# A change to a kernel

A Trainium2 kernel in raw Bass. Each change is traced through the code before it is run; then its result is given, and at the end why.

## The inputs

From the reference program:

~~~python
kernel_name = 'mk_macaron_d1_jaxref_r8_d968ab'
_drawn_inputs = setup_inputs
def setup_inputs(seed: int=0):
    np.random.seed(seed)
    _w = jnp.asarray
    def _L0_attn_setup():
        import jax, jax.numpy as jnp
        import numpy as np
        D_MODEL = 128
        N_HEADS = 4
        N_KV_HEADS = 2
        HEAD_DIM = D_MODEL // N_HEADS
        N_REP = N_HEADS // N_KV_HEADS
        EPS_RMS = 1e-06
        EPS_NORM = 1e-12
        def _rmsnorm(x, w):
            var = jnp.mean(jnp.square(x), axis=-1, keepdims=True)
            return x * jax.lax.rsqrt(var + EPS_RMS) * w
        def _l2norm(x):
            n = jnp.sqrt(jnp.sum(jnp.square(x), axis=-1, keepdims=True))
            return x / jnp.maximum(n, EPS_NORM)
        key = jax.random.key(seed)
        ks = jax.random.split(key, 8)
        B, L = (2, 512)
        s = 0.02
        return {'x': jax.random.normal(ks[0], (B, L, D_MODEL), dtype=jnp.float32), 'norm_w': jnp.ones((D_MODEL,), dtype=jnp.float32), 'Wq': jax.random.normal(ks[1], (D_MODEL, N_HEADS * HEAD_DIM), dtype=jnp.float32) * s, 'Wk': jax.random.normal(ks[2], (D_MODEL, N_KV_HEADS * HEAD_DIM), dtype=jnp.float32) * s, 'Wv': jax.random.normal(ks[3], (D_MODEL, N_KV_HEADS * HEAD_DIM), dtype=jnp.float32) * s, 'Wo': jax.random.normal(ks[4], (N_HEADS * HEAD_DIM, D_MODEL), dtype=jnp.float32) * s, 'gate': jnp.asarray(0.1, dtype=jnp.float32), 'log_temperature': jnp.asarray(np.log(10.0), dtype=jnp.float32)}
    _L0_attn_in = _L0_attn_setup()
    def _L0_ffn_setup():
        import jax, jax.numpy as jnp
        import numpy as np
        DIM = 128
        HIDDEN = 384
        SCALE = 1.0 / 127.0
        def _dequant(w_int, dtype):
            return w_int.astype(dtype) * jnp.asarray(SCALE, dtype)
        key = jax.random.key(seed)
        k_x, k_g, k_u, k_d = jax.random.split(key, 4)
        x = jax.random.normal(k_x, (4, 256, DIM), dtype=jnp.float32)
        w_gate = jax.random.randint(k_g, (HIDDEN, DIM), -127, 128, dtype=jnp.int32)
        w_up = jax.random.randint(k_u, (HIDDEN, DIM), -127, 128, dtype=jnp.int32)
        w_down = jax.random.randint(k_d, (DIM, HIDDEN), -127, 128, dtype=jnp.int32)
        return {'x': x, 'w_gate': w_gate, 'w_up': w_up, 'w_down': w_down}
    _L0_ffn_in = _L0_ffn_setup()
    _d = {'L0_attn_x': _L0_attn_in['x'], 'L0_attn_norm_w': _L0_attn_in['norm_w'], 'L0_attn_Wq': _L0_attn_in['Wq'], 'L0_attn_Wk': _L0_attn_in['Wk'], 'L0_attn_Wv': _L0_attn_in['Wv'], 'L0_attn_Wo': _L0_attn_in['Wo'], 'L0_attn_gate': _L0_attn_in['gate'], 'L0_attn_log_temperature': _L0_attn_in['log_temperature'], 'L0_ffn_w_gate': _L0_ffn_in['w_gate'], 'L0_ffn_w_up': _L0_ffn_in['w_up'], 'L0_ffn_w_down': _L0_ffn_in['w_down']}
    _x0 = _d['L0_attn_x']
    _d['L0_attn_x'] = jax.random.normal(jax.random.fold_in(jax.random.key(seed), 1), (8, 1024, 128), dtype=_x0.dtype)
    del _x0
    return _d
def setup_inputs(seed=0):
    import zlib
    import numpy as np
    out = dict(_drawn_inputs(seed))
    spreads = {'L0_attn_norm_w': (1.0, 0.6)}
    factors = {'L0_attn_Wq': 64.0, 'L0_attn_Wk': 64.0, 'L0_attn_Wv': 64.0, 'L0_attn_Wo': 64.0}
    for name, (base, spread) in spreads.items():
        noise = np.random.default_rng([zlib.crc32(name.encode()), seed]).standard_normal(out[name].shape)
        drawn = base * np.exp(spread * noise) if base else spread * noise
        out[name] = jnp.asarray(drawn.astype(out[name].dtype))
    for name, factor in factors.items():
        out[name] = (out[name] * factor).astype(out[name].dtype)
    return out
~~~

## The kernel

This version passes the check below. Parts that the changes do not touch are left out, as marked.

~~~python
import concourse.bass as bass
from concourse import mybir
from contextlib import ExitStack
dt = mybir.dt
ALU = mybir.AluOpType
ACT = mybir.ActivationFunctionType
AXX = mybir.AxisListType.X
def macaron_kernel(nc, x, norm_w, wq, wk, wv, wo, gate, log_temp, w_gate, w_up, w_down, out):
    f32, f16, bf16, i32 = dt.float32, dt.float16, dt.bfloat16, dt.int32
    P = 128
    B, L, D = x.shape
    HID = w_gate.shape[0]
    NJ = HID // P
    DQ, DK = wq.shape[1], wk.shape[1]
    HD = 32
    NH, NKV = DQ // HD, DK // HD
    NQK = NH + NKV
    TPC = 4
    CH = TPC * P
    NT = B * L // P
    NC = NT // TPC
    TPB = L // P
    QCS = L // CH
    LN_EPS, RMS_EPS, L2_MIN = 1e-5, 1e-6, 1e-12
    QSCALE = 64.0
    HOT = 32.0
# ... lines 27 to 30 left out
    with ctx:
        def sb(name, shape, d=f32):
            return ctx.enter_context(nc.sbuf_tensor(name, shape, d))
        def sem(name):
            return ctx.enter_context(nc.semaphore(name))
        X = sb("X", [P, NT, D])
        ident16 = sb("ident16", [P, P], f16)
        ident32 = sb("ident32", [P, P])
        causal = sb("causal", [P, P], bf16)
# ... lines 40 to 42 left out
        one = sb("one", [P, TPC])
# ... lines 44 to 51 left out
        NQKV = DQ + 2 * DK
# ... lines 53 to 60 left out
        hotflag = sb("hotflag", [1, 1], i32)
# ... lines 62 to 65 left out
        k_exp = sb("k_exp", [P, 1])
# ... lines 67 to 69 left out
        bns = sb("bns", [P, TPC, 6])
# ... lines 71 to 78 left out
        SG = sb("SG", [P, NJ, CH])
# ... lines 80 to 85 stand in the diff
        AXT = [sb(f"AXT{i}", [P, 2, CH], f16) for i in range(2)]
# ... lines 87 to 91 left out
        SS2 = sb("SS", [P, 2, TPC, NQK])
        R2 = sb("R", [P, 2, TPC, NQK])
        RT = sb("RT", [P, 2, TPC, NQK])
        SS = [SS2[:, i, :, :] for i in range(2)]
        R = [R2[:, i, :, :] for i in range(2)]
        QN = [sb(f"QN{i}", [P, TPC, NQK, HD]) for i in range(2)]
        ST = [sb(f"ST{i}", [P, NQK, TPC, 4, HD], f16) for i in range(2)]
        QKT = [sb(f"QKT{i}", [P, QCS, NQK, CH], f16) for i in range(2)]
# ... lines 100 to 109 left out
        ps = ctx.enter_context(nc.psum_tensor("ps", [P, 8, CH], f32))
        bank = [ps[:, 2 * i:2 * i + 2, :] for i in range(4)]
        G, U = ps[:, 0:NJ, :], ps[:, NJ:2 * NJ, :]
        XP = bank[3][:, 0, :]
        DN = bank[3][:, 1, :].rearrange("p (t d) -> p t d", t=TPC)
        SCORES = bank[0:2]
        PVD = bank[2][:, :, :]
# ... lines 117 to 124 stand in the diff
            "res", "out", "wd")]
        (a_stat, a_rstd, a_coef, a_xn, a_y, a_xh, a_xl, a_sq, a_ss, a_inv, a_qn, a_hi, a_h2, a_lo, a_full,
         a_free, a_cp, a_s, a_exp, a_pv, a_pvc, a_rd, a_on, a_oh, a_ol, a_mx, a_last) = [sem("a_" + n) for n in (
            "stat", "rstd", "coef", "xn", "y", "xh", "xl", "sq", "ss", "inv", "qn", "hi", "h2", "lo",
            "full", "free", "cp", "s", "exp", "pv", "pvc", "rd", "on", "oh", "ol", "mx", "last")]
        d_x, d_t, d_u = [[sem(f"{n}{i}") for i in range(2)] for n in ("d_x", "d_t", "d_u")]
        block = ctx.enter_context(nc.Block())
        def drive(eng, step, n, head, tail):
            for i in range(head):
                step(i, i)
            with eng.Fori(0, (n - head - tail) // 2) as it:
                for u in range(2):
# ... lines 137 to 159 stand in the diff
        def tile(c, t):
            if isinstance(c, int):
                return X[:, c * TPC + t, :]
            return X[:, bass.ds(c * TPC + t, 1), :].rearrange("p t d -> p (t d)")
        def o_norm(e, m, first=False):
# ... lines 165 to 172 left out
            e.activation(OH[:, :], ON[:, :], ACT.Copy).then_inc(a_oh, 1)
# ... lines 174 to 180 stand in the diff
                g = c + NC * ph
# ... lines 182 to 220 left out
            early = [[(op, 0) for op in stages], [(op, 1) for op in stages]]
            if ph:
                early = [[(op, c) for c in range(4) for op in stages], [(x_lo, 0)]]
# ... lines 224 to 226 left out
                return
# ... lines 228 to 235 stand in the diff
                if k >= 2 or ph:
                    e.wait_ge(s_xn, g - 1)
                e.tensor_tensor(RS[k % 2][:, :], MV[k % 2][:, :, 1], eps_ln[:, :], ALU.add)\
                    .then_inc(s_rstd, 1)
                e.tensor_tensor(NM[k % 2][:, :], MV[k % 2][:, :, 0], minus[:, :], ALU.mult)\
                    .then_inc(s_rstd, 1)
                e.wait_ge(s_rstd, 4 * g + 2)
                e.tensor_tensor(RS[k % 2][:, :], RS[k % 2][:, :], nhalf[:, 0:TPC], ALU.pow)\
                    .then_inc(s_rstd, 1)
                e.wait_ge(s_rstd, 4 * g + 3)
                e.tensor_tensor(NB[k % 2][:, :], NM[k % 2][:, :], RS[k % 2][:, :], ALU.mult)\
                    .then_inc(s_rstd, 1)
            def h_lo(k, c):
                e.wait_ge(s_hh, c + NC * ph + 1)
                e.tensor_tensor(HL[k % 2][:, :, :], H[k % 2][:, NW:, :], HH[k % 2][:, :, :],
                                ALU.subtract).then_inc(s_hl, 1)
            early = [[(rstd, 0), (rstd, 1)]]
            if ph:
                early += [[(rstd, 2), (rstd, 3)]]
            if when is not None:
# ... lines 256 to 263 stand in the diff
                if k >= 2 or ph:
                    e.wait_ge(s_xp, g - 1)
                for t in range(TPC):
                    i = e.activation(XN[k % 2][:, t, :], tile(c, t), ACT.Identity,
                                     bias=NB[k % 2][:, t:t + 1], scale=RS[k % 2][:, t:t + 1])
                i.then_inc(s_xn, 1)
            def x_hi(k, c):
                g = c + NC * ph
                e.wait_ge(s_xp, g + 1)
                if k >= 2 or ph:
                    e.wait_ge(s_up, g - 1)
                e.activation(XT[k % 2][:, 0, :], XP, ACT.Copy).then_inc(s_xh, 1)
            def silu(k, c):
# ... lines 277 to 281 left out
            def h_hi(k, c):
                e.wait_ge(s_h, c + NC * ph + 1)
                e.activation(HH[k % 2][:, :, :], H[k % 2][:, NW:, :], ACT.Copy).then_inc(s_hh, 1)
# ... lines 285 to 290 stand in the diff
            if when is not None:
# ... lines 292 to 300 stand in the diff
                if k >= 1 or ph:
# ... lines 302 to 312 left out
            def gate_(k, c):
# ... lines 314 to 349 left out
            def last_wo(k, c):
# ... lines 351 to 353 left out
            early = [(x_t, 0)]
            if ph:
                early += [(x_t, 1)]
            if when is not None:
# ... lines 358 to 364 stand in the diff
                    i_ = e.matmul(dst[:, t * P:(t + 1) * P], o_[:, t * P:(t + 1) * P],
                                  QKVO[:, wp, NQKV:], start=a == 0, stop=a == 2)
            return i_
        groups = [(qc, i) for qc in range(QCS) for i in range(TPC * (qc + 1))]
        NG = len(groups)
        G0 = TPC
# ... lines 371 to 376 stand in the diff
            return [("m", half, h, t, kb) for h in range(NH) for t in range(TPC)
                    for kb in range(half + 1)]
        def bank_uses(shift):
# ... lines 380 to 382 left out
            def uses_in(k, g):
# ... lines 384 to 386 left out
            seq = [(None, u) for u in planned(FIRST) + planned(LATE)] + \
                  [(k, u) for k in range(B) for g in range(NG) for u in uses_in(k, g)]
            reads = {a_cp: 0, a_free: 0}
            USE = {}
            for n, (k, u) in enumerate(seq):
                s = a_cp if u[0] == "qkv" else a_free
                reads[s] += 1
                USE[k, u] = (n, s, reads[s])
# ... lines 395 to 415 stand in the diff
                G = b * NG + g
# ... lines 417 to 421 left out
                for h in range(2):
                    o = SCORES[hp][:, h, 0:n]
                    i_ = e.matmul(o, QKT[k % 2][:, i // TPC, NH + hp, i % TPC * P:(i % TPC + 1) * P],
                                  QKT[k % 2][:, qc, 2 * hp + h, CH - n:CH], start=True, stop=True)
                if diag:
                    for h in range(2):
                        i_ = e.matmul(SCORES[hp][:, h, 0:P], ident16[:, :], causal[:, :], start=False,
                                      stop=True, skip_group_check=True)
                i_.then_inc(a_s, 1)
            def weigh(k, b, g):
# ... lines 432 to 438 left out
                done = i >= TPC * qc
# ... lines 440 to 445 left out
                for h in range(NH):
                    i_ = e.matmul(PVD[HD * h:HD * h + HD, 1, CH - n:CH], ones32[:, :],
                                  PT[g % 2][:, h, 0:n], start=i == 0, stop=done,
                                  skip_group_check=True)
                i_.then_inc(a_pv, 1)
# ... lines 451 to 458 stand in the diff
                    else:
                        await_read(e, pk, b + (pk - k), pu)
                if u[0] == "qkv":
                    half = u[1]
                    e.wait_ge(d_x[half], rb * 16 + 16)
# ... lines 464 to 470 stand in the diff
                    half, h, t, kb = u[1:]
                    if (h, t, kb) == (0, 0, 0):
# ... lines 473 to 495 stand in the diff
                        scores(k, b, g + 1, 0)
                        scores(k, b, g + 1, 1)
                    elif k + 1 < B:
                        scores(k + 1, b + 1, 0, 0)
                        scores(k + 1, b + 1, 0, 1)
                    weigh(k, b, g)
                    if k == 0 and g == 0:
                        for u in late:
                            use(None, None, u)
                    if k == B - 1 and g == 6:
                        await_read(e, B - 2, B - 2, ("wo", 0))
                        ffn_pe(e, 1, 0, 0)
                    for u in uses_in(k, g):
                        use(k, b, u)
            drive(e, step, B, 1, 3)
            for i in (1, 0):
# ... lines 512 to 518 stand in the diff
                for hp in range(2):
# ... lines 520 to 524 left out
            def x_hi(m, half):
                e.wait_ge(a_xn, m + 1)
                if m is not half:
                    e.wait_ge(d_x[half], (m - half) * 8)
                e.activation(AS[half][:, 0, :, :], AN[half][:, :, :], ACT.Copy).then_inc(a_xh, 1)
            def qkv_out(kk, m, k, b, half):
                for c in range(2):
                    src = await_full(e, k, b, ("qkv", half, c))
                    t0 = half * TPC + 2 * c
                    e.activation(V[kk % 2][:, t0:t0 + 2, :], src.rearrange("p (t n) -> p t n", t=2),
                                 ACT.Copy).then_inc(a_cp, 1)
                await_read(e, k, b, ("qkv", half, 1))
                t0 = half * TPC
                if not (isinstance(m, int) and m < 1):
                    e.wait_ge(a_ss, 2 * m - 1)
                e.activation(SQ[:, :, :], V[kk % 2][:, t0:t0 + TPC, 0:DQ + DK], ACT.Square)\
                    .then_inc(a_sq, 1)
            def stack_hi(m, half):
                e.wait_ge(a_qn, m + 1)
                if not (isinstance(m, int) and m < 2):
                    e.wait_ge((d_u if shift else d_t)[half], (m - half) * 8)
                e.activation(ST[half][:, :, :, 0, :].rearrange("p h t d -> p t h d"),
                             QN[half][:, :, :, :], ACT.Copy).then_inc(a_hi, 1)
            def pv_out(m, G, first=False):
                e.wait_ge(a_pv, G)
                if not first:
                    e.wait_ge(a_on, m)
# ... lines 552 to 563 stand in the diff
                m0 = 2 * (b + 1)
                for g in range(NG):
# ... lines 566 to 588 left out
                    if k + 2 < B and g in (9, 10):
                        x_hi(m0 + 2 + (g == 10), int(g == 10))
            drive(e, step, B, 1, 3)
# ... lines 592 to 597 stand in the diff
                e.tensor_tensor(rv[half][:, :], AMV[half][:, :, 1], eps_ln[:, :], ALU.add).then_inc(a_coef, 1)
                e.wait_ge(a_coef, 5 * m + 1)
                e.tensor_tensor(RMS[half][:, :], rv[half][:, :], eps_rms[:, :], ALU.mult).then_inc(a_coef, 1)
# ... lines 601 to 606 stand in the diff
                e.tensor_tensor(B1[half][:, :], rv[half][:, :], AMV[half][:, :, 0], ALU.mult).then_inc(a_coef, 1)
            def x_lo(m, half):
# ... lines 609 to 611 left out
            def stack_lo(m, half):
# ... lines 613 to 615 left out
                                ST[half][:, 0:NH, :, 0, :], ALU.subtract)
# ... lines 617 to 623 stand in the diff
            rstds(2, 0)
# ... lines 625 to 627 left out
            def step(k, b):
                m0 = 2 * (b + 1)
                nxt = k + 1 < B
                later = k + 2 < B
                if later:
                    rstds(m0 + 2, 0)
                if k >= 1:
                    o_lo(e, b * 2 - 1)
                if not nxt:
                    ffn_pool(e, 1, 0)
                    ffn_pool(e, 1, 1)
                if later:
                    rstds(m0 + 3, 1)
                if nxt:
                    stack_lo(m0, 0)
                    stack_lo(m0 + 1, 1)
                o_lo(e, b * 2)
                if later:
                    x_lo(m0 + 2, 0)
                    x_lo(m0 + 3, 1)
# ... lines 648 to 675 stand in the diff
                for t in range(TPC):
# ... lines 677 to 679 left out
            def sums(m, half):
                e.wait_ge(a_sq, m + 1)
                e.tensor_reduce(SS[half][:, :, :], SQ[:, :, :].rearrange("p t (h d) -> p t h d", d=HD),
                                AXX, ALU.add).then_inc(a_ss, 1)
# ... lines 684 to 706 stand in the diff
                e.tensor_tensor(
                    QN[half][:, :, :, :],
                    V[kk % 2][:, t0:t0 + TPC, 0:DQ + DK].rearrange("p t (h d) -> p t h d", d=HD),
                    R[half][:, :, :].unsqueeze(3).to_broadcast([P, TPC, NQK, HD]), ALU.mult)\
# ... lines 711 to 717 stand in the diff
            def rows(m, k, b, half):
# ... lines 719 to 733 left out
            def wo_out(k, b, u, c):
# ... lines 735 to 750 stand in the diff
                rows(half, None, None, half)
# ... lines 752 to 755 left out
            def step(k, b):
                m0 = (b + 1) * 2
# ... lines 758 to 765 left out
                if later:
                    stats(m0 + 3, m0 + 3, 1)
# ... lines 768 to 779 stand in the diff
                    stack_hi2(m0, 0)
# ... lines 781 to 791 left out
                if later:
                    add_norm(m0 + 2, m0 + 2, 0)
                    add_norm(m0 + 3, m0 + 3, 1)
# ... lines 795 to 814 stand in the diff
                            transpose=True).then_inc(done, 16)
            def qk(m):
# ... lines 817 to 820 left out
                stack(m, NQK, d_t[m % 2])
# ... lines 822 to 835 stand in the diff
            e.dma_start(X[:, 0:TPC, :], xt[:, 0:TPC, :]).then_inc(s_xin[0], 16)
            e.dma_start(w_int[:, 0:NJ, :], w_gate.rearrange("(j p) d -> p j d", p=P)).then_inc(s_w, 16)
            e.dma_start(w_int[:, NJ:2 * NJ, :], w_up.rearrange("(j p) d -> p j d", p=P))\
                .then_inc(s_w, 16)
            e.dma_start(w_int[:, 2 * NJ:3 * NJ, :], w_down.rearrange("d (j p) -> d j p", p=P))\
                .then_inc(s_w, 16)
            e.dma_start(X[:, TPC:2 * TPC, :], xt[:, TPC:2 * TPC, :]).then_inc(s_xin[1], 16)
            for c in range(2, NC):
# ... lines 844 to 851 stand in the diff
                    .then_inc(s_out, 16)
            e.wait_ge(s_out, NC * 16)
        @block.gpsimd
        def _(e):
# ... lines 856 to 872 left out
            e.affine_select(out=causal[:, :], in_=causal[:, :], compare_op=ALU.is_ge, fill=MASKED,
                            base=0, pattern=[[1, P]], channel_multiplier=-1).then_inc(s_const, 1)
            ffn_pool(e, 0, 0)
# ... lines 876 to 884 stand in the diff
        def _(e):
            e.dma_start(qkvo[:, 0:DQ], wq).then_inc(s_wo_in, 16)
            e.dma_start(qkvo[:, DQ:DQ + DK], wk).then_inc(s_wo_in, 16)
# ... lines 888 to 890 left out
            e.dma_start(gate_t[:, :], bass.AP(gate.tensor, 0, on_all)).then_inc(s_wo_in, 16)
            e.dma_start(lt_t[:, :], bass.AP(log_temp.tensor, 0, on_all)).then_inc(s_wo_in, 16)
# ... lines 893 to 898 stand in the diff
                lo, hi = 8 * r, min(8 * r + 8, 6 * NJ)
# ... lines 900 to 908 stand in the diff
            n = [0]
            def link(i):
                n[0] += 1
                i.then_inc(s_one, 1)
                e.wait_ge(s_one, n[0])
# ... lines 914 to 920 left out
            e.wait_ge(s_wo_in, 7 * 16)
            link(e.tensor_scalar(qkvo[:, 0:NQKV], qkvo[:, 0:NQKV], normw[:, 0:1], None, ALU.mult))
# ... lines 923 to 928 stand in the diff
            link(e.tensor_scalar(m4[:, 2:3].bitcast(i32), m4[:, 1:2].bitcast(i32), 0x7f800000, None,
# ... lines 930 to 951 left out
            e.wait_ge(s_wpe, 6)
# ... lines 953 to 958 stand in the diff
                link(e.tensor_tensor(QKVO[:, 1, :], qkvo[:, :], QKVO[:, 0, :], ALU.subtract))
                link(e.tensor_scalar(k_lim[:, :], ipw[:, 2:3], ipw[:, 2:3], None, ALU.mult))
# ... lines 961 to 977 stand in the diff
            e.wait_ge(s_const, 2)
            e.wait_ge(s_wprep, 1)
            e.matmul(bank[0][0:4, 0, 0:P], colmax[:, :], ident32[:, :], is_transpose=True,
                     start=True, stop=True).then_inc(s_wpe, 1)
# ... lines 982 to 987 stand in the diff
                dst = w_bank[r].bitcast(f16)
# ... lines 989 to 992 left out
            e.matmul(bank[1][0:1, 1, 0:P], lomax[:, :], ident32[:, :], is_transpose=True,
                     start=True, stop=True).then_inc(s_wpe, 1)
            ffn_pe(e, 0, 0, 0)
# ... lines 996 to 1010 stand in the diff
def kernel(**inputs):
# ... lines 1012 to 1016 left out
    for name in _INS:
# ... lines 1018 to 1021 left out
        args.append(nc.dram_tensor(f"in_{name}", a.shape, mybir.dt.from_np(a.dtype),
                                   kind="ExternalInput").ap())
    shape = arrays["in_L0_attn_x"].shape
    args.append(nc.dram_tensor("result", shape, mybir.dt.float32, kind="ExternalOutput").ap())
# ... lines 1026 to 1028 left out
~~~

## The check

Each version is built for the chip and then run in the instruction-level simulator with its race detector on. The run must end, and the outputs must be finite and agree with the reference within bounds. A version can fail by a data race, a semaphore race, a deadlock, NaN or inf, wrong values, a read of memory that it has not written, or a refusal by the build. The simulator fills memory that was never written with NaN and refuses most reads of bytes that still belong to an earlier tile.

## Change 1, to the kernel above

~~~diff
--- before.py
+++ after.py
@@ -80,6 +80,7 @@
         H = [sb(f"H{i}", [P, NJ, CH]) for i in range(2)]
         HH = [sb(f"HH{i}", [P, NJ - NW, CH], f16) for i in range(2)]
         HL = [sb(f"HL{i}", [P, NJ - NW, CH], f16) for i in range(2)]
+        abns = sb("abns", [P, TPC, 6])
         AMV = [sb(f"AMV{i}", [P, TPC, 2]) for i in range(2)]
         AN = [sb(f"AN{i}", [P, TPC, P]) for i in range(2)]
         AS = [sb(f"AS{i}", [P, 2, TPC, P], f16) for i in range(2)]
@@ -117,8 +118,8 @@
         MB = [bank[3][:, i, :] for i in range(2)]
         w_bank = [bank[2][:, 0, :], bank[2][:, 1, :], bank[0][:, 1, :]]
         s_xin = [sem(f"s_xin{i}") for i in range(2)]
-        (s_w, s_wo_in, s_one, s_wready, s_wprep, s_wt, s_wpe, s_kact, s_const) = [sem("s_" + n) for n in (
-            "w", "wo_in", "one", "wready", "wprep", "wt", "wpe", "kact", "const")]
+        (s_w, s_wo_in, s_one, s_wready, s_wprep, s_wt, s_wpe, s_kact, s_const, s_hot) = [sem("s_" + n) for n in (
+            "w", "wo_in", "one", "wready", "wprep", "wt", "wpe", "kact", "const", "hot")]
         (s_stat, s_rstd, s_xn, s_xp, s_xh, s_xl, s_gate, s_up, s_silu, s_h, s_hh, s_hl, s_dn,
          s_res, s_out, s_wd) = [sem("s_" + n) for n in (
             "stat", "rstd", "xn", "xp", "xh", "xl", "gate", "up", "silu", "h", "hh", "hl", "dn",
@@ -137,23 +138,26 @@
                     step(head + u, it * 2 + (head + u))
             for i in range(n - tail, n):
                 step(i, i)
-        def pipeline(eng, ops, early=(), after={}):
+        def pipeline(eng, ops, early=(), after={}, end=0):
             lo, hi = min(o for o, _ in ops), max(o for o, _ in ops)
             first = 2 - lo
-            first += (NC - hi - first) % 2
+            last = NC - hi - end
+            first += (last - first) % 2
             def step(k, c):
                 for off, op in ops:
                     if 0 <= k + off < NC and (op, k + off) not in early:
                         op(k + off, c + off)
-            for i in range(-hi, first):
-                step(i, i)
-            with eng.Fori(0, (NC - hi - first) // 2) as it:
-                for u in range(2):
-                    step(first + u, it * 2 + (first + u))
-            for i in range(NC - hi, NC - lo):
+            def single(i):
                 step(i, i)
                 if i in after:
                     after[i]()
+            for i in range(-hi, first):
+                single(i)
+            with eng.Fori(0, (last - first) // 2) as it:
+                for u in range(2):
+                    step(first + u, it * 2 + (first + u))
+            for i in range(last, NC - lo):
+                single(i)
         def tiles(c):
             return X[:, bass.ds(c * TPC, TPC), :] if not isinstance(c, int) else \
                 X[:, c * TPC:(c + 1) * TPC, :]
@@ -174,7 +178,7 @@
         def o_lo(e, m):
             e.wait_ge(a_oh, m + 1)
             e.tensor_tensor(OL[:, :], ON[:, :], OH[:, :], ALU.subtract).then_inc(a_ol, 1)
-        def ffn_dve(e, ph, when=None, after={}):
+        def ffn_dve(e, ph, when=None, after={}, end=0):
             def stats(k, c):
                 if ph == 0:
                     e.wait_ge(s_xin[k % 2], (c - k % 2) * 8 + 16)
@@ -228,8 +232,8 @@
             early = sum(early, [])
             pipeline(e, [(0, hidden), (2, x_lo), (1, last_o_norm), (5, stats), (5, sums_there),
                          (0, last_wo_out), (-1, residual), (5, aggregate)],
-                     early, after)
-        def ffn_pool(e, ph, when=None, after={}):
+                     early, after, end)
+        def ffn_pool(e, ph, when=None, after={}, end=0):
             def rstd(k, c):
                 g = c + NC * ph
                 e.wait_ge(s_stat, 2 * g + 2)
@@ -256,8 +260,8 @@
                 for op, c in early[when]:
                     op(c, c)
                 return
-            pipeline(e, [(4, rstd), (0, h_lo)], sum(early, []), after)
-        def ffn_act(e, ph, when=None, after={}):
+            pipeline(e, [(4, rstd), (0, h_lo)], sum(early, []), after, end)
+        def ffn_act(e, ph, when=None, after={}, project_out=None):
             def normalise(k, c):
                 g = c + NC * ph
                 e.wait_ge(s_rstd, 4 * g + 4)
@@ -285,6 +289,9 @@
             def last_o_hi(k, c):
                 if ph and k == 0:
                     o_hi(e, 2 * B - 1)
+            def first_out(k, c):
+                if ph == 0 and k == NC - 1:
+                    project_out()
             early = [(normalise, 0)]
             if ph:
                 early += [(normalise, 1), (x_hi, 0), (normalise, 2)]
@@ -292,9 +299,10 @@
                 op, c = early[when]
                 op(c, c)
                 return
-            pipeline(e, [(0, silu), (2, x_hi), (0, last_o_hi), (3, normalise), (0, h_hi)],
+            pipeline(e, [(0, silu), (2, x_hi), (0, last_o_hi), (3, normalise), (0, first_out),
+                         (0, h_hi)],
                      early, after)
-        def ffn_pe(e, ph, low, when=None):
+        def ffn_pe(e, ph, low, when=None, after={}):
             def x_t(k, c):
                 g = c + NC * ph
                 e.wait_ge(s_xn, g + 1)
@@ -358,7 +366,8 @@
                 op, c = early[when]
                 op(c, c)
                 return
-            pipeline(e, [(1, gate_), (-1, down), (1, up), (0, last_wo), (3, x_t)], early)
+            pipeline(e, [(1, gate_), (-1, down), (1, up), (0, last_wo), (3, x_t)], early,
+                     after)
         def project(e, dst):
             for t in range(TPC):
                 for a, (o_, wp) in enumerate([(OH, 0), (OL, 0), (OH, 1)]):
@@ -371,6 +380,7 @@
         USES = {0: [("qkv", 0, 0), ("qkv", 0, 1)], 1: [("qkv", 1, 0), ("qkv", 1, 1)],
                 3: [("wo", 1)], 8: [("rows", 0)], 10: [("wo", 0)], 11: [("rows", 1)]}
         MOVED = {0: [], 1: [], 3: USES[0], 4: USES[1]}
+        FIRST_BANKS = [XP] + [ps[:, i, :] for i in range(3)]
         FIRST = [("qkv", h, c) for h in range(2) for c in range(2)] + [("rows", 0)]
         LATE = [("rows", 1)]
         def row_uses(half):
@@ -395,21 +405,23 @@
             in_batch = [u for g in range(NG) for u in uses_in(1, g)]
             PER = {a_cp: sum(u[0] == "qkv" for u in in_batch),
                    a_free: sum(u[0] != "qkv" for u in in_batch), a_full: len(in_batch)}
+            def home(n):
+                return FIRST_BANKS[n] if n < 4 else MB[n % 2]
             def at_batch(s, k, b, v):
                 return v if k is None or isinstance(b, int) else v + (b - k) * PER[s]
             def await_full(e, k, b, u):
                 n = USE[k, u][0]
                 e.wait_ge(a_full, at_batch(a_full, k, b, n + 1))
-                return MB[n % 2]
+                return home(n)
             def await_read(e, k, b, u):
                 n, s, v = USE[k, u]
                 e.wait_ge(s, at_batch(s, k, b, v))
-            return uses_in, await_full, await_read, seq, USE
+            return uses_in, await_full, await_read, seq, USE, home
         def width(g):
             qc, i = groups[g]
             return CH - max(0, i - TPC * qc) * P
-        def att_pe(e, shift):
-            uses_in, _, await_read, seq, USE = bank_uses(shift)
+        def att_pe(e, shift, first_half=None):
+            uses_in, _, await_read, seq, USE, home = bank_uses(shift)
             def scores(k, b, g, hp):
                 qc, i = groups[g]
                 n = width(g)
@@ -451,8 +463,8 @@
             def use(k, b, u):
                 rb = 0 if k is None else b + 1 if u[0] != "wo" else b - u[1]
                 n = USE[k, u][0]
-                q = n % 2
-                if n >= 2:
+                dst = home(n)
+                if n >= 4:
                     pk, pu = seq[n - 2]
                     if k is None or isinstance(b, int):
                         await_read(e, pk, pk, pu)
@@ -464,7 +476,7 @@
                     for t in range(2):
                         tt = 2 * u[2] + t
                         for a, (xp, wp) in enumerate([(0, 0), (1, 0), (0, 1)]):
-                            i_ = e.matmul(MB[q][:, t * NQKV:(t + 1) * NQKV],
+                            i_ = e.matmul(dst[:, t * NQKV:(t + 1) * NQKV],
                                           AXT[half][:, xp, tt * P:(tt + 1) * P],
                                           QKVO[:, wp, 0:NQKV], start=a == 0, stop=a == 2)
                 elif u[0] == "m":
@@ -473,23 +485,33 @@
                         e.wait_ge(d_t[half], rb * 16 + 16)
                     kp = 0 if k is None else (k + 1) % 2
                     n_ = CH if kb < half else (t + 1) * P
-                    i_ = e.matmul(MB[q][:, 0:n_], QKT[kp][:, half, h, t * P:(t + 1) * P],
+                    i_ = e.matmul(dst[:, 0:n_], QKT[kp][:, half, h, t * P:(t + 1) * P],
                                   QKT[kp][:, kb, NH + h // 2, 0:n_], start=True, stop=True)
                     if kb == half:
-                        i_ = e.matmul(MB[q][:, t * P:(t + 1) * P], causal[:, :], ident16[:, :],
+                        i_ = e.matmul(dst[:, t * P:(t + 1) * P], causal[:, :], ident16[:, :],
                                       start=False, stop=True, skip_group_check=True)
                 else:
                     e.wait_ge(a_ol, rb * 2 + u[1] + 1)
                     if (k, u) == (B - 1, ("wo", 0)):
                         e.wait_ge(s_xl, NC + 1)
-                    i_ = project(e, MB[q])
+                    i_ = project(e, dst)
                 i_.then_inc(a_full, 1)
-            first = [u for k, u in seq if k is None and u[:2] != ("m", 1)]
-            late = [u for k, u in seq if k is None and u not in first]
-            for u in first:
-                use(None, None, u)
+            if first_half is not None:
+                e.wait_ge(s_silu, NC)
+                for c in range(2):
+                    use(None, None, ("qkv", first_half, c))
+                return
+            first = [u for k, u in seq if k is None and u[0] != "qkv" and u[:2] != ("m", 1)]
+            late = [u for k, u in seq if k is None and u[0] != "qkv" and u not in first]
+            e.wait_ge(a_cp, 4)
+            e.wait_ge(s_h, NC)
+            if shift:
+                e.wait_ge(s_res, NC)
+                for u in first:
+                    use(None, None, u)
             scores(0, 0, 0, 0)
             scores(0, 0, 0, 1)
+            e.wait_ge(s_res, NC)
             def step(k, b):
                 for g in range(NG):
                     if g + 1 < NG:
@@ -512,7 +534,7 @@
                 await_read(e, B - 1, B - 1, ("wo", i))
             ffn_pe(e, 1, 0, 1)
         def att_act(e, shift, first=None):
-            _, await_full, await_read, _, _ = bank_uses(shift)
+            _, await_full, await_read, _, _, _ = bank_uses(shift)
             def exps(k, b, g):
                 n = width(g)
                 G = b * NG + g
@@ -552,12 +574,14 @@
                 for i in range(2):
                     e.activation(PVS[:, i, :], PVD[:, i, :], ACT.Copy).then_inc(a_pvc, 1)
             if first is not None:
-                x_hi(first[1], first[1])
+                what, half = first
+                if what == "x_hi":
+                    x_hi(half, half)
+                elif what == "qkv_out":
+                    qkv_out(0, half, None, None, half)
+                else:
+                    stack_hi(half, half)
                 return
-            for half in range(2):
-                qkv_out(0, half, None, None, half)
-            stack_hi(0, 0)
-            stack_hi(1, 1)
             exps(0, 0, 0)
             HEAD = {5: 0, 6: 1, 7: 2, 9: 3}
             def step(k, b):
@@ -592,6 +616,9 @@
             pv_out(B * 2 - 1, B * NG)
         def att_pool(e, first=None):
             def rstds(m, half):
+                rstds_a(m, half)
+                rstds_b(m, half)
+            def rstds_a(m, half):
                 e.wait_ge(a_stat, 2 * m + 2)
                 if not (isinstance(m, int) and m < 2):
                     e.wait_ge(a_y, m - 1)
@@ -601,6 +628,7 @@
                 e.wait_ge(a_coef, 5 * m + 2)
                 e.tensor_tensor(RMS[half][:, :], RMS[half][:, :], AMV[half][:, :, 1], ALU.add)
                 e.tensor_tensor(rv[half][:, :], rv[half][:, :], nhalf[:, 0:TPC], ALU.pow).then_inc(a_coef, 1)
+            def rstds_b(m, half):
                 e.wait_ge(a_coef, 5 * m + 3)
                 e.tensor_tensor(RMS[half][:, :], RMS[half][:, :], nhalf[:, 0:TPC], ALU.pow).then_inc(a_rstd, 1)
                 e.tensor_tensor(A1[half][:, :], rv[half][:, :], one[:, :], ALU.add).then_inc(a_coef, 1)
@@ -617,7 +645,7 @@
                 e.tensor_tensor(ST[half][:, NH:NQK, :, 1, :], qn[:, NH:NQK, :, :],
                                 ST[half][:, NH:NQK, :, 0, :], ALU.subtract).then_inc(a_lo, 1)
             if first is not None:
-                {"rstds": rstds, "x_lo": x_lo}[first[0]](first[1], first[1])
+                {"rstds_a": rstds_a, "rstds_b": rstds_b, "x_lo": x_lo}[first[0]](first[1], first[1])
                 return
             stack_lo(0, 0)
             stack_lo(1, 1)
@@ -648,28 +676,29 @@
             drive(e, step, B, 1, 3)
             o_lo(e, B * 2 - 1)
         def att_dve(e, shift, first=None):
-            _, await_full, await_read, _, _ = bank_uses(shift)
+            _, await_full, await_read, _, _, _ = bank_uses(shift)
             def stats(m, c, half):
                 if not (isinstance(m, int) and m < 2):
                     e.wait_ge(a_coef, 5 * m - 5)
                 if not (isinstance(m, int) and m < 1):
                     e.wait_ge(a_stat, 2 * m)
                 for t in range(TPC):
-                    i = e.bn_stats(bns[:, t, :], tile(c, t))
+                    i = e.bn_stats(abns[:, t, :], tile(c, t))
                 i.then_inc(a_stat, 1)
                 e.wait_ge(a_stat, 2 * m + 1)
                 e.memset(bridge[:, :], 0.0)
                 for t in range(TPC):
-                    i = e.bn_aggr(AMV[half][:, t, :], bns[:, t, :])
+                    i = e.bn_aggr(AMV[half][:, t, :], abns[:, t, :])
                 i.then_inc(a_stat, 1)
-            def normalise(m, c, half):
+            def normalise(m, c, half, part=(0, TPC)):
                 e.wait_ge(a_rstd, m + 1)
                 if not (isinstance(m, int) and m < 2):
                     e.wait_ge(a_xl, m - 1)
-                for t in range(TPC):
+                for t in range(*part):
                     i = e.tensor_scalar(AN[half][:, t, :], tile(c, t), AMV[half][:, t, 0:1],
                                         RMS[half][:, t:t + 1], ALU.subtract, ALU.mult)
-                i.then_inc(a_xn, 1)
+                if part[1] == TPC:
+                    i.then_inc(a_xn, 1)
             def add_norm(m, c, half):
                 e.wait_ge(a_coef, 5 * m + 5)
                 e.wait_ge(a_xn, m + 1)
@@ -684,23 +713,20 @@
                 e.wait_ge(a_ss, 2 * m + 1)
                 e.tensor_scalar(SS[half][:, :, :], SS[half][:, :, :], 1.0 / (QSCALE * QSCALE), k_lim[:, 0:1],
                                 ALU.mult, ALU.max).then_inc(a_ss, 1)
-            def norms(b):
-                n = 10 * b
-                e.wait_ge(a_ss, 4 * b + 4)
-                e.tensor_scalar(R2[:, :, :, :].bitcast(i32), SS2[:, :, :, :].bitcast(i32), -0.5,
-                                float(0x5f3759df), ALU.mult, ALU.add).then_inc(a_inv, 1)
+            def norms(n, ss, lo, hi):
+                e.wait_ge(a_ss, ss)
+                S2, Y, T = SS2[:, lo:hi, :, :], R2[:, lo:hi, :, :], RT[:, lo:hi, :, :]
+                e.tensor_scalar(Y.bitcast(i32), S2.bitcast(i32), -0.5, float(0x5f3759df), ALU.mult,
+                                ALU.add).then_inc(a_inv, 1)
                 for r in range(3):
                     e.wait_ge(a_inv, n + 3 * r + 1)
-                    e.scalar_tensor_tensor(RT[:, :, :, :], R2[:, :, :, :], -0.5, SS2[:, :, :, :],
-                                           ALU.mult, ALU.mult).then_inc(a_inv, 1)
+                    e.scalar_tensor_tensor(T, Y, -0.5, S2, ALU.mult, ALU.mult).then_inc(a_inv, 1)
                     e.wait_ge(a_inv, n + 3 * r + 2)
-                    e.tensor_tensor(RT[:, :, :, :], RT[:, :, :, :], R2[:, :, :, :], ALU.mult)\
-                        .then_inc(a_inv, 1)
+                    e.tensor_tensor(T, T, Y, ALU.mult).then_inc(a_inv, 1)
                     e.wait_ge(a_inv, n + 3 * r + 3)
-                    e.scalar_tensor_tensor(R2[:, :, :, :], RT[:, :, :, :], 1.5, R2[:, :, :, :],
-                                           ALU.add, ALU.mult).then_inc(a_inv, 1)
-            def unit(kk, b, m, half):
-                e.wait_ge(a_inv, 10 * b + 10)
+                    e.scalar_tensor_tensor(Y, T, 1.5, Y, ALU.add, ALU.mult).then_inc(a_inv, 1)
+            def unit(kk, done, m, half):
+                e.wait_ge(a_inv, done)
                 if not (isinstance(m, int) and m < 2):
                     e.wait_ge(a_lo, m - 1)
                 t0 = half * TPC
@@ -711,7 +737,7 @@
                     .then_inc(a_qn, 1)
             def stack_hi2(m, half):
                 e.wait_ge(a_hi, m + 1)
-                if shift:
+                if shift and not (isinstance(m, int) and m < 2):
                     e.memset(ST[half][:, 0:NH, :, 3, 0:2], 0.0)
                 e.tensor_copy(ST[half][:, 0:NH, :, 1, :], ST[half][:, 0:NH, :, 0, :])
                 e.tensor_copy(ST[half][:, NH:NQK, :, 2, :], ST[half][:, NH:NQK, :, 0, :]).then_inc(a_h2, 1)
@@ -735,16 +761,20 @@
                 src = await_full(e, k, b, u).rearrange("p (t d) -> p t d", t=TPC)
                 e.scalar_tensor_tensor(tiles(c), src, k_wo[:, 0:1], tiles(c), ALU.mult, ALU.add)\
                     .then_inc(a_free, 1)
+            if first == "units":
+                sums(0, 0)
+                norms(0, 2, 0, 1)
+                unit(0, 10, 0, 0)
+                sums(1, 1)
+                stack_hi2(0, 0)
+                norms(10, 4, 1, 2)
+                unit(0, 20, 1, 1)
+                stack_hi2(1, 1)
+                return
             if first is not None:
-                {"stats": stats, "normalise": normalise, "add_norm": add_norm}[first[0]](
-                    first[1], first[1], first[1])
+                what, half, *part = first
+                {"stats": stats, "normalise": normalise, "add_norm": add_norm}[what](half, half, half, *part)
                 return
-            sums(0, 0)
-            sums(1, 1)
-            norms(0)
-            for half in range(2):
-                unit(0, 0, half, half)
-                stack_hi2(half, half)
             stats(2, 2, 0)
             stats(3, 3, 1)
             for half in range(2):
@@ -768,12 +798,12 @@
                 if nxt:
                     sums(m0, 0)
                     sums(m0 + 1, 1)
-                    norms(b + 1)
+                    norms(10 * b + 20, 4 * b + 8, 0, 2)
                 if k >= 1:
                     wo_out(k, b, ("wo", 1), b * 2 - 1)
                 if nxt:
-                    unit(k + 1, b + 1, m0, 0)
-                    unit(k + 1, b + 1, m0 + 1, 1)
+                    unit(k + 1, 10 * b + 30, m0, 0)
+                    unit(k + 1, 10 * b + 30, m0 + 1, 1)
                 if k == 0:
                     o_norm(e, b * 2, True)
                 if nxt:
@@ -795,20 +825,22 @@
                 if nxt:
                     rows(m0 + 1, k, b, 1)
             drive(e, step, B, 1, 3)
-        def by_heat(e, att):
-            hot = e.value_load(hotflag[0:1, 0:1], min_val=0, max_val=1)
+        def is_hot(e):
+            e.wait_ge(s_hot, 1)
+            return e.value_load(hotflag[0:1, 0:1], min_val=0, max_val=1)
+        def by_heat(e, att, hot):
             with e.If(hot > 0):
                 att(e, True)
             with e.Else():
                 att(e, False)
+        def turn_x(e, m):
+            e.wait_ge(a_xl, m + 1)
+            if m >= 2:
+                e.wait_ge(a_cp, 2 * m - 2)
+            e.dma_start(AXT[m % 2].rearrange("p s (t n) -> p (s t) n", n=P),
+                        AS[m % 2].rearrange("p s t n -> p (s t) n"), transpose=True)\
+                .then_inc(d_x[m % 2], 16)
         def turn(e, shift):
-            def x(m):
-                e.wait_ge(a_xl, m + 1)
-                if m >= 2:
-                    e.wait_ge(a_cp, 2 * m - 2)
-                e.dma_start(AXT[m % 2].rearrange("p s (t n) -> p (s t) n", n=P),
-                            AS[m % 2].rearrange("p s t n -> p (s t) n"), transpose=True)\
-                    .then_inc(d_x[m % 2], 16)
             def stack(m, heads, done):
                 e.dma_start(QKT[m // QCS % 2][:, m % 2, 0:heads, :].rearrange("p h (t n) -> p (h t) n", n=P),
                             ST[m % 2][:, 0:heads, :, :, :].rearrange("p h t s d -> p (h t) (s d)"),
@@ -822,14 +854,12 @@
                 if shift:
                     e.wait_ge(a_mx, 3 * m + 3)
                     stack(m, NH, d_u[m % 2])
-            x(0)
-            x(1)
             for k in range(B):
                 for half in range(2):
                     qk(2 * k + half)
                 for half in range(2):
                     if k + 1 < B:
-                        x(2 * k + 2 + half)
+                        turn_x(e, 2 * k + 2 + half)
         on_all = [[0, P], [1, 1]]
         @block.sync
         def _(e):
@@ -844,8 +874,10 @@
                 e.wait_ge(s_xin[c % 2], (c // 2) * 16)
                 e.dma_start(X[:, c * TPC:(c + 1) * TPC, :], xt[:, c * TPC:(c + 1) * TPC, :])\
                     .then_inc(s_xin[c % 2], 16)
-            e.wait_ge(s_wready, 2)
-            by_heat(e, turn)
+            hot = is_hot(e)
+            for half in range(2):
+                turn_x(e, half)
+            by_heat(e, turn, hot)
             for c in range(NC):
                 e.wait_ge(s_res, NC + c + 1)
                 e.dma_start(ot[:, c * TPC:(c + 1) * TPC, :], X[:, c * TPC:(c + 1) * TPC, :])\
@@ -876,9 +908,12 @@
             e.wait_ge(s_wt, 3)
             e.tensor_tensor(WD[:, :, :], WT[:, 0, 2 * NJ:2 * NJ + NW, :], WT[:, 1, 2 * NJ:2 * NJ + NW, :],
                             ALU.add).then_inc(s_wd, 1)
-            ffn_pool(e, 0, None, {NC - 3: lambda: att_pool(e, ("rstds", 0)),
-                               NC - 2: lambda: att_pool(e, ("rstds", 1)),
-                               NC - 1: lambda: [att_pool(e, ("x_lo", h)) for h in range(2)]})
+            ffn_pool(e, 0, None, {NC - 8: lambda: att_pool(e, ("rstds_a", 0)),
+                                  NC - 7: lambda: att_pool(e, ("rstds_b", 0)),
+                                  NC - 6: lambda: att_pool(e, ("rstds_a", 1)),
+                                  NC - 5: lambda: att_pool(e, ("rstds_b", 1)),
+                                  NC - 3: lambda: att_pool(e, ("x_lo", 0)),
+                                  NC - 2: lambda: att_pool(e, ("x_lo", 1))}, 4)
             att_pool(e)
             ffn_pool(e, 1)
         @block.scalar
@@ -893,6 +928,7 @@
             e.wait_ge(s_wo_in, 7 * 16)
             e.activation(k_exp[:, :], lt_t[:, :], ACT.Exp).then_inc(s_kact, 1)
             ffn_act(e, 0, 0)
+            hot = is_hot(e)
             w16 = WT[:, :, :, :].rearrange("p s j n -> p (s j) n")
             for r in range(3):
                 e.wait_ge(s_wpe, 3 + r)
@@ -900,9 +936,14 @@
                 src = w_bank[r].bitcast(f16).rearrange("p (j n) -> p j n", n=P)
                 e.activation(w16[:, lo:hi, :], src[:, 0:hi - lo, :], ACT.Copy).then_inc(s_wt, 1)
             e.wait_ge(s_wready, 1)
-            ffn_act(e, 0, None, {NC - 1: lambda: [att_act(e, False, ("x_hi", h)) for h in range(2)]})
+            ffn_act(e, 0, None, {NC - 4: lambda: att_act(e, False, ("x_hi", 0)),
+                                 NC - 2: lambda: att_act(e, False, ("x_hi", 1)),
+                                 NC - 1: lambda: att_act(e, False, ("qkv_out", 1))},
+                    lambda: att_act(e, False, ("qkv_out", 0)))
+            for half in range(2):
+                att_act(e, False, ("stack_hi", half))
             e.wait_ge(s_wready, 2)
-            by_heat(e, att_act)
+            by_heat(e, att_act, hot)
             ffn_act(e, 1)
         @block.vector
         def _(e):
@@ -923,6 +964,8 @@
             e.tensor_reduce(colmax[:, 2:3], qkvo[:, 0:NQKV], AXX, ALU.max, apply_absolute_value=True)
             e.tensor_reduce(colmax[:, 3:4], qkvo[:, NQKV:], AXX, ALU.max, apply_absolute_value=True)\
                 .then_inc(s_wprep, 1)
+            e.wait_ge(s_kact, 1)
+            e.tensor_scalar(hotflag[:, :], k_exp[0:1, 0:1], HOT, None, ALU.is_gt).then_inc(s_hot, 1)
             e.wait_ge(s_wpe, 1)
             link(e.tensor_reduce(m4[:, 0:1], bank[0][0:4, 0, 0:P], AXX, ALU.max))
             link(e.tensor_scalar(m4[:, 1:2], m4[:, 0:1], 1e-30, None, ALU.max))
@@ -953,6 +996,7 @@
             link(e.tensor_reduce(lo1[:, :], bank[1][0:1, 1, 0:P], AXX, ALU.max))
             e.tensor_scalar(loflag[:, :], lo1[:, :], 0.0, None, ALU.is_gt).then_inc(s_wready, 1)
             def attention_weights():
+                e.wait_ge(s_hot, 1)
                 link(e.tensor_scalar(qkvo[:, 0:NQKV], qkvo[:, 0:NQKV], ipw[:, 2:3], None, ALU.mult))
                 link(e.tensor_scalar(qkvo[:, NQKV:], qkvo[:, NQKV:], ipw[:, 3:4], None, ALU.mult))
                 link(e.tensor_copy(QKVO[:, 0, :], qkvo[:, :]))
@@ -961,17 +1005,25 @@
                 link(e.tensor_scalar(k_lim[:, :], k_lim[:, :], (L2_MIN / QSCALE) ** 2, 1e-37, ALU.mult,
                                      ALU.max))
                 link(e.tensor_scalar(k_wo[:, :], gate_t[:, :], pw[:, 2:3], pw[:, 3:4], ALU.mult, ALU.mult))
-                e.wait_ge(s_kact, 1)
-                link(e.tensor_scalar(hotflag[:, :], k_exp[0:1, 0:1], HOT, None, ALU.is_gt))
                 e.tensor_scalar(k_exp[:, :], k_exp[:, :], 1.0 / (QSCALE * QSCALE), None, ALU.mult)\
                     .then_inc(s_wready, 1)
-            def first_rows(stage):
-                for half in range(2):
-                    att_dve(e, False, (stage, half))
-            ffn_dve(e, 0, None, {NC - 4: lambda: first_rows("stats"),
-                              NC - 1: lambda: (first_rows("normalise"), attention_weights()),
-                              NC: lambda: first_rows("add_norm")})
-            by_heat(e, att_dve)
+            def first_rows(*stage):
+                return lambda: att_dve(e, False, stage)
+            flags = []
+            def weights_and_flag():
+                attention_weights()
+                flags.append(is_hot(e))
+            ffn_dve(e, 0, None, {-1: weights_and_flag,
+                                 NC - 9: first_rows("stats", 0),
+                                 NC - 8: first_rows("stats", 1),
+                                 NC - 6: first_rows("normalise", 0, (0, 2)),
+                                 NC - 5: first_rows("normalise", 0, (2, TPC)),
+                                 NC - 4: first_rows("normalise", 1, (0, 2)),
+                                 NC - 3: first_rows("normalise", 1, (2, TPC)),
+                                 NC - 1: lambda: att_dve(e, False, "units")}, 4)
+            for half in range(2):
+                first_rows("add_norm", half)()
+            by_heat(e, att_dve, flags[0])
             ffn_dve(e, 1)
         @block.tensor
         def _(e):
@@ -982,6 +1034,7 @@
             e.wait_ge(s_wprep, 2)
             e.matmul(bank[1][:, 0, 0:4], m4[:, 3:4].to_broadcast([4, P]), ident32[0:4, 0:4],
                      start=True, stop=True).then_inc(s_wpe, 1)
+            hot = is_hot(e)
             e.wait_ge(s_wprep, 3)
             blocks = [(s, j) for s in range(2) for j in range(3 * NJ)]
             for r in range(3):
@@ -996,15 +1049,16 @@
             e.wait_ge(s_wt, 3)
             e.wait_ge(s_wready, 1)
             low = e.value_load(loflag[0:1, 0:1], min_val=0, max_val=1)
-            def ffn(ph):
+            def ffn(ph, after={}):
                 with e.If(low > 0):
-                    ffn_pe(e, ph, 1)
+                    ffn_pe(e, ph, 1, None, after)
                 with e.Else():
-                    ffn_pe(e, ph, 0)
-            ffn(0)
-            e.wait_ge(s_res, NC)
-            e.wait_ge(s_wready, 2)
-            by_heat(e, att_pe)
+                    ffn_pe(e, ph, 0, None, after)
+            def first_projection(half):
+                e.wait_ge(s_wready, 2)
+                att_pe(e, False, half)
+            ffn(0, {NC - 2: lambda: first_projection(0), NC - 1: lambda: first_projection(1)})
+            by_heat(e, att_pe, hot)
             ffn(1)
 _INS = ["L0_attn_x", "L0_attn_norm_w", "L0_attn_Wq", "L0_attn_Wk", "L0_attn_Wv", "L0_attn_Wo",
         "L0_attn_gate", "L0_attn_log_temperature", "L0_ffn_w_gate", "L0_ffn_w_up", "L0_ffn_w_down"]
~~~

### Trace

1. Hunks in order.
 - `abns` is new, 96 bytes per partition. Semaphore `s_hot` is new.
 - `pipeline` gains `end` and runs `after` on head steps too; `end`, `after` and `project_out` reach the four ffn functions.
 - `FIRST_BANKS` and `home(n)` replace `MB[n % 2]` for uses 0 to 3. `att_pe` gains `first_half` and new waits.
 - `att_act`, `att_pool` and `att_dve` expose their start-up pieces. `norms` takes counts and a half. The `ST` slot 3 memset is skipped for m < 2.
 - `is_hot` and `turn_x` leave the branches. `hotflag` is written early, `attention_weights` moves to step -1, and the first batch's preparation interleaves with FFN phase 0.

2. Sizes: NC = 16, B = 8, NJ = 3, NQK = 6, CH = 512. `G` is PSUM banks 0-2, `U` 3-5, `XP` 6, `DN` 7.

3. Does the new split of `pipeline` skip or repeat chunks?
 - DVE: lo -1, hi 5, end 4, so last = 7 and first = 3; singles -5..2, two trips for 3..6, singles 7..16.
 - Pool: last 8, first 2, singles 8..15.
 - ACT: last 13, first 2+1 = 3. PE: last 13, first 3, since (13-3) is even.
 - Every `after` key lies in a single range: DVE -1 and 7..15, Pool 8..14, ACT 12, 14, 15, PE 14, 15. In the loops the smallest k+off is 2 on DVE, clear of the early chunks 0 and 1. The counts hold.

4. Is `hotflag` complete for every reader, and `k_exp` safe from the later scaling?
 - DVE waits `s_kact` 1, which ACT raises with the exponential before any dependence on DVE's later work. Then `.then_inc(s_hot, 1)`.
 - Each `is_hot` waits `s_hot` 1 before `value_load`. `attention_weights` also waits `s_hot` 1 before scaling `k_exp` in place. Both orders are explicit.
 - `flags` is filled in a single step, outside a `Fori`.

5. Are the rows of the first batch final when read early?
 - DVE `stats(0)` and `stats(1)` follow steps 7 and 8; `residual(0)` and `residual(1)` ran at steps 1 and 2 on that queue, which the Trainium skill calls strict FIFO. Many instructions, with waits, lie between.
 - FFN statistics keep `bns`; attention uses `abns`, written by `bn_stats` before `bn_aggr` behind `a_stat` 2m+1.
 - Pool `rstds_a(0)` after its step 8 waits `a_stat` 2. It raises `a_coef` to 3, and `rstds_b` waits 5m+3 = 3. The next `rstds_a(1)` waits 6, its own first increment after five.
 - `normalise` in parts increments `a_xn` only when `part[1] == TPC`, once per half. `a_xn` ends at 2, as the waits m+1 expect.

6. PSUM of the first projections: uses 0..3 go to banks 6, 0, 1, 2. Is anyone still there?
 - After PE step 14, `gate_(15)` and `up(15)` are issued. `e.wait_ge(s_silu, NC)` makes ACT's sixteen readings of `G` complete, and implies the gate matmuls of chunk 15, whose operand was taken from `XP`. The bodies of `gate_` and `silu` are left out; the wait value matches one increment per chunk, the pattern of `s_h` and `s_hh`.
 - `x_t(15)` was step 12, so `XP` is not rewritten.
 - Meanwhile DVE reads banks 3-5 and 7, and ACT reads 6 and 0 while PE may fill 1 and 2. No bank meets two engines.

7. Does the later attention reuse these banks too soon?
 - `att_pe` waits `a_cp` 4 and `s_h` 16 before `scores`, which writes banks 0-3. It waits `s_res` 16 before `step`, and in the hot branch also before `first`.
 - Use 4 has `home` bank 6 and waits use 2's reading, `a_cp` 3; the blanket `a_cp` 4 covers use 0 in that bank. Use 5 takes bank 7 after `s_res`. From use 6 on, n-2 is again the same bank's previous use. Closed by those waits.

8. Does any engine wait for itself at the end of phase 0?
 - ACT step 15: `silu(15)`, then `first_out`, which needs `a_full` 2. PE supplies it after `s_silu` 16, `s_wready` 2 and `d_x[0]` 16.
 - `d_x[0]`: DVE normalise after 11, ACT `x_hi(0)` after 12, Pool `x_lo(0)` after 13, then `turn_x`. None needs a step after 14.
 - PE step 15 runs `down(14)` with H of chunk 14, then half 1 with `d_x[1]` from ACT and Pool step 14. ACT runs `h_hi(15)` before `qkv_out(1)`, so `down(15)` at PE step 16 is fed.
 - DVE after step 15 runs "units": `sums(0,0)` needs `a_sq` 1. ACT's second square waits `a_ss` 1, supplied by that sum. `sums(1,1)` needs `a_sq` 2. `stack_hi2(0,0)` needs ACT's `stack_hi(0)`, emitted after `qkv_out(1)` and waiting only `a_qn` 1. `residual(15)` follows at step 16, and nothing in the chain waits `s_res` 16. No cycle.

9. Counts in `norms`: each call increments `a_inv` 1+9 = 10 times. Start-up runs 0..10 and 10..20, and `unit` waits 10 and 20. In batch b the base is 10b+20 and `unit` waits 10b+30: b = 0 gives 20 and 30, b = 6, the last with a successor, gives 80 and 90. `a_ss` 4b+8 equals the old 4(b+1)+4. Halves of `SS2`, `R2`, `RT` are disjoint, so half 1 cannot disturb `unit` of half 0.

10. Who zeroes `ST` slot 3 for m = 0, 1 in the hot branch? The memset no longer runs there, and no printed line fills it. The cold branch never ran that memset, yet the stack transpose reads all four slots and the passing cold result rests on them; an initial fill must lie in left-out lines, and the first use only needs that. The drawn log temperature gives exp = 10, below `HOT` 32, so the cold branch executes.

11. Weights earlier: `QKVO`, `k_lim` and `k_wo` are produced at DVE step -1 through chained `link`s, after the `colmax` reductions of `qkvo` on the same queue. PE waits `s_wready` 2 before its first projection; `sums` on DVE comes later than the links. `add_norm` now follows the pipeline, before `stats(2)`, with `a_coef` and `a_xn` waits intact.

12. Weighing: the riskiest new access is the projection into banks 0-2 and 6 during the FFN tail, closed by `e.wait_ge(s_silu, NC)` before it and `e.wait_ge(a_cp, 4)` after it. What remains is unseen: the bodies of `silu` and `hidden`, and whether any left-out buffer shares storage. No printed line shows a fault, so a pass is forecast.

Verdict before the run: it passes the check (chance of passing: 82 in 100).

### Result

The version read memory that it had not written, or went out of bounds.

~~~text
RuntimeError: Attempt to read data for sbuf tensor AS0 (id: 65) accessed memory that's uninitialized
~~~

## Trying a fix

The message says that a read of `AS0` met bytes never written. In `ffn_act` the printed offsets give lo 0 and hi 3, and `end` stays 0, so `last` is 13 and `first` is 3. The `Fori` covers steps 3 to 12; `after` runs only in singles -3 to 2 and 13 to 15. The new key `NC - 4` is 12, so `x_hi(0)` is never emitted. `x_hi(1)`, after step 14, then supplies the first `a_xh`, which likely releases Pool's `x_lo(0)` onto the unwritten `AS[0]`. A repair has to emit `x_hi(0)` in a single step before `x_hi(1)`. Key `NC - 3` does so without moving loop bounds, as an `end` would. The DVE, Pool and PE keys all fall on single steps.

~~~diff
--- before.py
+++ after.py
@@ -937,5 +937,5 @@
                 e.activation(w16[:, lo:hi, :], src[:, 0:hi - lo, :], ACT.Copy).then_inc(s_wt, 1)
             e.wait_ge(s_wready, 1)
-            ffn_act(e, 0, None, {NC - 4: lambda: att_act(e, False, ("x_hi", 0)),
+            ffn_act(e, 0, None, {NC - 3: lambda: att_act(e, False, ("x_hi", 0)),
                                  NC - 2: lambda: att_act(e, False, ("x_hi", 1)),
                                  NC - 1: lambda: att_act(e, False, ("qkv_out", 1))},
~~~

`x_hi(0)` now follows ACT step 13, waits `a_xn` 1 from DVE step 11, and raises the first `a_xh` ahead of `x_hi(1)`. Pool needs it only after its step 13, whose `h_lo(13)` is fed by ACT's `h_hi(13)` beforehand; PE needs `d_x[0]` only after step 14. No waiting cycle appears. The remaining risk is a fault hidden so far in the FFN tail, where `silu`, `hidden` and any shared storage are left out. Chance of passing: 83 in 100.

The patched version passed the check.

The patched version passed the check, not run on a chip. This bears out the missing `x_hi(0)`; that `x_hi(1)` released `x_lo(0)` rests on left-out lines. The patch cures the fault and gives up one step of the intended overlap. `ffn_act` could instead pass `pipeline` an `end` of 1, which makes step 12 a single step and keeps the key `NC - 4`.

## Why change 1 failed

The rule is in the code: `if i in after` stands only in `single`, so work keyed to a step of the `Fori` is dropped without an error. Before the change both halves' `x_hi` hung on ACT key `NC - 1`, a step of the unrolled tail.

A chip would be harmed as well: the program lacks the instruction, so half 0 would use stale bytes, or a wait on `a_xh` could stay short (not run).

The trace in hindsight. Step 3 went wrong. It wrote "ACT: last 13, first 2+1 = 3" and then "Every `after` key lies in a single range: ... ACT 12, 14, 15". It wrote out the single ranges for DVE and Pool, but compared no key with the ACT range, which its own two numbers fix.

The printed code was enough: the ACT call passes `NC - 4` without any `end`, while the DVE and Pool calls pass 4.

Step 8 inherited the error with "ACT `x_hi(0)` after 12", and so accepted a `d_x[0]` chain with a missing ACT link. In the patched version that link follows step 13, and the chain closes. Step 12's "No printed line shows a fault" is false for the same reason. The key ranges recounted for DVE (singles -5 to 2 and 7 to 16), Pool (from 8) and PE (13 to 16) hold.

To carry over. Where callbacks are keyed by step in a schedule that is split into unrolled steps and a runtime loop, compute the loop's range for each engine, parity adjustment included, and check every key against it. A key inside the loop drops its work silently.
